# A change to a kernel

A Trainium2 kernel in Tile for eight cores. Each change is traced through the code before it is run; then its result is given, and at the end why.

## The reference

~~~python
import numpy as np
import jax
import jax.numpy as jnp
def _softmax(x, axis=-1):
    return jax.nn.softmax(x, axis=axis)
def _gelu(x):
    return jax.nn.gelu(x, approximate=True)
def _silu(x):
    return jax.nn.silu(x)
def _sigmoid(x):
    return jax.nn.sigmoid(x)
def _layernorm(x, axis=-1, eps=1e-05):
    m = jnp.mean(x, axis=axis, keepdims=True)
    v = jnp.var(x, axis=axis, keepdims=True)
    return (x - m) / jnp.sqrt(v + eps)
def _scatter_add(tgt, idx, src, axis=0):
    return tgt.at[idx].add(src)
def _segment_sum(src, seg, n):
    return jax.ops.segment_sum(src, seg, n)
kernel_name = 'mk_macaron_d1_jaxref_r4_4761e6'
def setup_float32(seed: int=0):
    np.random.seed(seed)
    _w = jnp.asarray
    def _L0_attn_setup():
        import jax, jax.numpy as jnp
        import numpy as np
        H = 256
        B_SZ = 4
        L = 512
        key = jax.random.key(0)
        ks = jax.random.split(key, 7)
        s_in = 1.0 / np.sqrt(H)
        x = jax.random.normal(ks[0], (B_SZ, L, H), dtype=jnp.float32)
        W_proj = jax.random.uniform(ks[1], (4 * H, H), minval=-s_in, maxval=s_in, dtype=jnp.float32)
        W_delta = jax.random.uniform(ks[2], (H, H), minval=-s_in, maxval=s_in, dtype=jnp.float32)
        b_delta = jax.random.uniform(ks[3], (H,), minval=-s_in, maxval=s_in, dtype=jnp.float32)
        A = 0.02 * jax.random.normal(ks[4], (1, 1, H), dtype=jnp.float32)
        Bp = 0.02 * jax.random.normal(ks[5], (1, H, 1), dtype=jnp.float32)
        D = jnp.ones((1,), dtype=jnp.float32)
        return {'x': x, 'W_proj': W_proj, 'A': A, 'Bp': Bp, 'D': D, 'W_delta': W_delta, 'b_delta': b_delta}
    _L0_attn_in = _L0_attn_setup()
    def _L0_ffn_setup():
        import math
        import jax, jax.numpy as jnp
        import numpy as np
        CAPACITY_FACTOR = 1.25
        key = jax.random.key(0)
        ks = jax.random.split(key, 5)
        B, S, H, F, E = (4, 1024, 256, 256, 32)
        scale_in = 1.0 / math.sqrt(H)
        scale_mid = 1.0 / math.sqrt(F)
        return {'x': jax.random.normal(ks[0], (B, S, H), dtype=jnp.float32), 'w_router': jax.random.normal(ks[1], (H, E), dtype=jnp.float32) * scale_in, 'w_gate': jax.random.normal(ks[2], (E, H, F), dtype=jnp.float32) * scale_in, 'w_up': jax.random.normal(ks[3], (E, H, F), dtype=jnp.float32) * scale_in, 'w_down': jax.random.normal(ks[4], (E, F, H), dtype=jnp.float32) * scale_mid}
    _L0_ffn_in = _L0_ffn_setup()
    _d = {'L0_attn_x': _L0_attn_in['x'], 'L0_attn_W_proj': _L0_attn_in['W_proj'], 'L0_attn_A': _L0_attn_in['A'], 'L0_attn_Bp': _L0_attn_in['Bp'], 'L0_attn_D': _L0_attn_in['D'], 'L0_attn_W_delta': _L0_attn_in['W_delta'], 'L0_attn_b_delta': _L0_attn_in['b_delta'], 'L0_ffn_w_router': _L0_ffn_in['w_router'], 'L0_ffn_w_gate': _L0_ffn_in['w_gate'], 'L0_ffn_w_up': _L0_ffn_in['w_up'], 'L0_ffn_w_down': _L0_ffn_in['w_down']}
    _x0 = _d['L0_attn_x']
    _d['L0_attn_x'] = jax.random.normal(jax.random.fold_in(jax.random.key(0), 1), (8, 2048, 256), dtype=_x0.dtype)
    del _x0
    return _d
def reference_float32(L0_attn_x, L0_attn_W_proj, L0_attn_A, L0_attn_Bp, L0_attn_D, L0_attn_W_delta, L0_attn_b_delta, L0_ffn_w_router, L0_ffn_w_gate, L0_ffn_w_up, L0_ffn_w_down):
    def _L0_attn_ref(x, W_proj, A, Bp, D, W_delta, b_delta):
        import jax, jax.numpy as jnp
        import numpy as np
        H = 256
        B_SZ = 4
        L = 512
        h = x.shape[-1]
        proj = x @ W_proj.T
        delta, Bs, Cs, residual = jnp.split(proj, 4, axis=-1)
        delta = jax.nn.softplus(delta @ W_delta.T + b_delta)
        A1 = A[0, 0]
        B1 = Bp[0, :, 0]
        dA = jnp.exp(delta * A1) * B1
        dB = jnp.cumsum(delta * B1, axis=1)
        uC = jnp.sum(x * Cs, axis=1, keepdims=True)
        Csum = jnp.sum(Cs, axis=1, keepdims=True)
        y = dA * uC + dB * Csum
        return y + residual * D
    def _L0_ffn_ref(x, w_router, w_gate, w_up, w_down):
        import math
        import jax, jax.numpy as jnp
        import numpy as np
        CAPACITY_FACTOR = 1.25
        B, S, H = x.shape
        E = w_gate.shape[0]
        T = B * S
        C = int(math.ceil(CAPACITY_FACTOR * T / E))
        xt = x.reshape(T, H)
        logits = xt @ w_router
        probs = jax.nn.softmax(logits, axis=-1)
        top1 = jnp.argmax(probs, axis=-1)
        gate = jnp.take_along_axis(probs, top1[:, None], axis=1)[:, 0]
        onehot = jax.nn.one_hot(top1, E, dtype=jnp.int32)
        pos = jnp.cumsum(onehot, axis=0)[jnp.arange(T), top1] - 1
        accepted = pos < C
        slot = jnp.where(accepted, top1 * C + pos, E * C)
        buf = jnp.zeros((E * C + 1, H), dtype=x.dtype).at[slot].set(xt)
        buf = buf[:E * C].reshape(E, C, H)
        g = jnp.einsum('ech,ehf->ecf', buf, w_gate)
        u = jnp.einsum('ech,ehf->ecf', buf, w_up)
        y = jnp.einsum('ecf,efh->ech', jax.nn.silu(g) * u, w_down)
        out_tok = y.reshape(E * C, H)[jnp.clip(slot, 0, E * C - 1)]
        out_tok = jnp.where(accepted[:, None], out_tok * gate[:, None], 0.0)
        return (xt + out_tok).reshape(B, S, H)
    x = L0_attn_x
    x = x + 0.5 * _L0_ffn_ref(_layernorm(x, axis=-1), L0_ffn_w_router, L0_ffn_w_gate, L0_ffn_w_up, L0_ffn_w_down)
    x = x + _L0_attn_ref(_layernorm(x, axis=-1), L0_attn_W_proj, L0_attn_A, L0_attn_Bp, L0_attn_D, L0_attn_W_delta, L0_attn_b_delta)
    x = x + 0.5 * _L0_ffn_ref(_layernorm(x, axis=-1), L0_ffn_w_router, L0_ffn_w_gate, L0_ffn_w_up, L0_ffn_w_down)
    return x
_drawn_inputs = setup_float32
def setup_float32(seed=0):
    import zlib
    import numpy as np
    out = dict(_drawn_inputs(seed))
    spreads = {}
    factors = {}
    for name, (base, spread) in spreads.items():
        noise = np.random.default_rng([zlib.crc32(name.encode()), seed]).standard_normal(out[name].shape)
        drawn = base * np.exp(spread * noise) if base else spread * noise
        out[name] = jnp.asarray(drawn.astype(out[name].dtype))
    for name, factor in factors.items():
        out[name] = (out[name] * factor).astype(out[name].dtype)
    return out
def setup_inputs():
    return {k: jnp.asarray(v).astype(jnp.bfloat16) for k, v in setup_float32(0).items()}
def reference(**inputs):
    out = reference_float32(**{k: v.astype(jnp.float32) for k, v in inputs.items()})
    return jax.tree.map(lambda v: v.astype(jnp.bfloat16), out)
~~~

## The kernel

This version passes the check below. Parts that the changes do not touch are left out, as marked.

~~~python
import contextlib
import numpy as np
from concourse import mybir, bass
from concourse.libnrt import (
    PhysicalAddress,
    get_dma_mask_from_physical,
    logical_to_physical_core_id,
)
dt = mybir.dt
AF = mybir.ActivationFunctionType
ALU = mybir.AluOpType
AX = mybir.AxisListType
P, H, E, NT, L = 128, 256, 32, 16, 2048
NG, GT = 4, 4
CAP = 640
OV = 15
NB = 48
EPS = 1e-5
F32, BF, I32 = dt.float32, dt.bfloat16, dt.int32
# ... lines 20 to 22 left out
class K:
    pass
LNEXP = "natural_log_exp_and_others"
def load_consts(k):
    nc, cp = k.nc, k.cp
    ident = np.eye(P, dtype=np.float32)
    tri = np.triu(np.ones((P, P), np.float32), 1)
    rev = np.tile((E - np.arange(E)).astype(np.float32), (P, 1))
    pidx = np.arange(P, dtype=np.float32)[:, None]
    oio = np.tile(np.arange(OV, dtype=np.float32), (P, 1))
    eio = np.tile(np.arange(E, dtype=np.float32), (P, 1))
    packed = np.concatenate([ident, tri, rev, pidx, oio, eio], 1)
# ... lines 35 to 39 left out
    k.pidx = ct[:, 2 * P + E : 2 * P + E + 1]
    q = 2 * P + E + 1
    k.oio = ct[:, q : q + OV]
    k.eio = ct[:, q + OV : q + OV + E]
# ... lines 44 to 47 left out
    k.ones = cp.tile([P, 512], BF, name="ones")
    nc.vector.memset(k.ones[:], 1.0)
# ... lines 50 to 55 left out
    before = np.zeros((8, P, 8), np.float32)
# ... lines 57 to 59 left out
    k.before = cp.tile([P, 8], F32, name="before")
    pid = nc.sync.partition_id()
    nc.sync.dma_start(
        out=k.before[:],
        in_=btab[bass.ds(pid, 1), :, :].rearrange("a p r -> (a p) r"),
# ... lines 65 to 70 left out
def sp_dma(k, out, in_):
    d = k.nc.sync.dma_start(out=out, in_=in_)
    if k.sp_last is not None:
        after(k, d, k.sp_last)
    k.sp_last = d
def load_expert_weights(k, q):
    for e0 in (4 * q, 4 * q + 2):
        es = slice(e0, e0 + 2)
        for kk in range(2):
            rows = slice(kk * P, (kk + 1) * P)
            for s, name in ((2 * kk, "L0_ffn_w_gate"), (2 * kk + 1, "L0_ffn_w_up"), (4 + kk, "L0_ffn_w_down")):
                sp_dma(k, k.W[:, es, s, :], k.ins[name][es, rows, :].rearrange("e p f -> p e f"))
def load_blocks(k, f, q):
    xrows = f.xbuf[:, :].rearrange("(e r) h -> r e h", r=L)
    if q == 0:
        f.xbs = [k.sp.tile([P, 16, H], BF, name=n) for n in ("xlT", "dl")]
    sp_dma(k, f.xbs[q // 4][:, 4 * (q % 4) : 4 * (q % 4) + 4, :], xrows[0:P, 4 * q : 4 * q + 4, :])
def after(k, inst, prev):
    k.tc.add_manual_dep(
        inst.ins,
        prev.ins.name,
        mybir.DependencyInfo(mybir.DependencyClass.NoSync, mybir.DependencyReason.DATA),
        reason="phase order",
    )
def layernorm_group(k, src, g, dst, f=None):
    nc, sp = k.nc, k.sp
    st = sp.tile([P, GT, 6], F32, name="ln_st")
    mv = sp.tile([P, GT, 2], F32, name="ln_mv")
    for j in range(GT):
        nc.vector.bn_stats(st[:, j, :], src[:, g * GT + j, :])
# ... lines 101 to 103 left out
    if f is None:
        nc.vector.tensor_scalar(ve[:], mv[:, :, 1], EPS, None, ALU.add)
        k.pows.append(nc.gpsimd.tensor_tensor(rstd[:], ve[:], k.nhalf[:], ALU.pow))
    else:
        ln = nc.scalar.activation(ve[:], mv[:, :, 1], AF.Ln, bias=k.eps[:])
        if k.behind is not None:
            after(k, ln, k.behind)
        nc.scalar.activation(rstd[:], ve[:], AF.Exp, scale=-0.5)
    nb = sp.tile([P, GT], F32, name="ln_nb")
    nc.vector.scalar_tensor_tensor(nb[:], mv[:, :, 0], -1.0, rstd[:], ALU.mult, ALU.mult)
    for j in range(GT):
        if j:
            nc.scalar.activation(
                dst[:, g * GT + j, 0:H],
                src[:, g * GT + j, :],
                AF.Identity,
                bias=nb[:, j : j + 1],
                scale=rstd[:, j : j + 1],
            )
        else:
            nc.vector.tensor_scalar(
                dst[:, g * GT + j, 0:H],
                src[:, g * GT + j, :],
                rstd[:, j : j + 1],
                nb[:, j : j + 1],
                ALU.mult,
                ALU.add,
            )
    if f is not None:
        ts = slice(g * GT, (g + 1) * GT)
        nc.vector.tensor_scalar(f.hs[:, ts], rstd[:], 0.5, 1.0, ALU.mult, ALU.add)
        nc.vector.tensor_scalar(f.hb[:, ts], nb[:], 0.5, None, ALU.mult)
def transpose_group(k, src, g, dst):
    nc = k.nc
    tp = k.pp.tile([P, 2, GT, P], BF, name="pA")
    for kk in range(2):
        for j in range(GT):
            nc.tensor.transpose(tp[:, kk, j, :], src[:, g * GT + j, kk * P : (kk + 1) * P], k.ident[:])
    nc.scalar.copy(dst, tp[:].rearrange("p k j t -> p k (j t)"))
def ffn_front_group(k, f, g):
    nc, sp = k.nc, k.sp
    layernorm_group(k, f.src, g, f.xn, f)
    xnT = sp.tile([P, 2, GT * P], BF, name="xnT")
    transpose_group(k, f.xn, g, xnT[:])
    lg = k.pp.tile([P, GT, E], F32, name="pB")
    for j in range(GT):
        for kk in range(2):
            nc.tensor.matmul(
                lg[:, j, :], lhsT=xnT[:, kk, j * P : (j + 1) * P], rhs=k.wr[:, kk, :], start=kk == 0, stop=kk == 1
            )
    ts = slice(g * GT, (g + 1) * GT)
    mx = sp.tile([P, GT], F32, name="mx")
    nc.vector.tensor_reduce(mx[:], lg[:], AX.X, ALU.max)
    nc.vector.tensor_tensor(f.ds[:, ts, :], lg[:], mx[:].unsqueeze(2).to_broadcast([P, GT, E]), ALU.subtract)
    sc = sp.tile([P, GT, E], F32, name="sc")
    revb = k.rev.unsqueeze(1).to_broadcast([P, GT, E])
    nc.vector.scalar_tensor_tensor(sc[:], f.ds[:, ts, :], 0.0, revb, ALU.is_equal, ALU.mult)
    nc.vector.tensor_reduce(f.fi[:, ts], sc[:], AX.X, ALU.max)
    nc.vector.tensor_tensor(
        f.oh[:, ts, :], revb, f.fi[:, ts].unsqueeze(2).to_broadcast([P, GT, E]), ALU.is_equal
    )
    rk = k.pp.tile([P, GT, E], F32, name="pC")
    oh = f.oh
    t0 = g * GT
    nc.tensor.matmul(
        rk[:].rearrange("p j e -> p (j e)"),
        lhsT=k.ident[:],
        rhs=k.zero[:],
# ... lines 172 to 178 stand in the diff
            rhs=oh[:, t, :].unsqueeze(1).to_broadcast([P, GT, E]),
            start=False,
            stop=False,
            skip_group_check=True,
        )
    for j in range(1, GT):
        for jj in range(j):
            nc.tensor.matmul(
                rk[:, j, :],
                lhsT=k.ones[:, 0:P],
                rhs=oh[:, t0 + jj, :],
                start=False,
                stop=False,
                skip_group_check=True,
            )
    nc.tensor.matmul(
        rk[:].rearrange("p j e -> p (j e)"),
        lhsT=k.tri[:],
        rhs=oh[:, ts, :].rearrange("p j e -> p (j e)"),
        start=False,
        stop=True,
    )
    rs = sp.tile([P, GT, E], F32, name="rs")
    nc.vector.tensor_tensor(rs[:], rk[:], oh[:, ts, :], ALU.mult)
# ... lines 203 to 209 stand in the diff
            out_offset=bass.IndirectOffsetOnAxis(ap=f.ri[:, t0 + j : t0 + j + 1], axis=0),
            in_=f.xn[:, t0 + j, :],
            in_offset=None,
        )
        key = f"scatter{f.i}"
        k.tc.declare_no_dep(sc_i.ins, group=key, reason="each token has a row of its own")
        k.tc.add_to_no_dep_group(key, sc_i.ins)
def ffn_probs(k, f):
    nc, sp = k.nc, k.sp
    ex = sp.tile([P, NT, E], F32, name="sel")
    f.ex_last = nc.scalar.activation(ex[:], f.ds[:], AF.Exp)
    se = sp.tile([P, NT], F32, name="se")
    nc.vector.tensor_reduce(se[:], ex[:], AX.X, ALU.add)
    f.gt = sp.tile([P, NT], F32, name="gt")
# ... lines 224 to 238 stand in the diff
    nc, sp = k.nc, k.sp
    prv = sp.tile([P, 8, E], F32, name="prv")
    nc.vector.tensor_tensor(prv[:], f.every[:], k.before[:].unsqueeze(2).to_broadcast([P, 8, E]), ALU.mult)
    prior = sp.tile([P, E], F32, name="prior")
# ... lines 243 to 254 stand in the diff
    nc.vector.tensor_scalar(nb[:], c2[:], -float(f.skip), 0.0, ALU.add, ALU.max)
    cum = sp.tile([P, E], F32, name="cum")
    nc.vector.tensor_tensor_scan(cum[:], k.ones[:, 0:E], nb[:], 0.0, ALU.mult, ALU.add)
    bb = sp.tile([P, E], F32, name=f"bb{f.i}")
    nc.vector.tensor_tensor(bb[:], cum[:], nb[:], ALU.subtract)
    f.tot = sp.tile([P, 1], I32, name=f"tot{f.i}")
    nc.vector.tensor_copy(f.tot[:], cum[:, E - 1 : E])
    def col(name):
        return sp.tile([P, 1], F32, name=name)
    done, eo, bo, no = sp.tile([P, E], F32, name="done"), col("eo"), col("bo"), col("no")
    nc.vector.scalar_tensor_tensor(done[:], cum[:], k.pidx, k.ones[:, 0:E], ALU.is_le, ALU.mult, accum_out=eo[:])
# ... lines 266 to 281 stand in the diff
        dgv[:],
        k.ident[:, 0:NB].unsqueeze(1).to_broadcast([P, 3, NB]),
        vals[:].unsqueeze(2).to_broadcast([P, 3, NB]),
        ALU.mult,
    )
    mp = k.pp.tile([P, 3, NB], F32, name="pB")
    nc.tensor.matmul(
        mp[:].rearrange("p a o -> p (a o)"),
        lhsT=k.ones[:, 0:P],
        rhs=dgv[:].rearrange("p a o -> p (a o)"),
        start=True,
        stop=True,
    )
    f.oe = sp.tile([P, NB], I32, name=f"oe{f.i}")
    nc.vector.tensor_copy(f.oe[:], mp[:, 0, :])
    i1 = sp.tile([P, NB], F32, name="i1")
    nc.vector.tensor_scalar(i1[:], mp[:, 2, :], k.pidx, None, ALU.min)
    i2 = sp.tile([P, NB], F32, name="i2")
    nc.vector.scalar_tensor_tensor(i2[:], mp[:, 1, :], float(P), i1[:], ALU.mult, ALU.add)
    f.orow = sp.tile([P, NB], I32, name=f"orow{f.i}")
    nc.vector.scalar_tensor_tensor(f.orow[:], mp[:, 0, :], float(L), i2[:], ALU.mult, ALU.add)
    f.bb = bb
# ... lines 304 to 337 stand in the diff
    yos = [sp.tile([P, 16, H], BF, name=n) for n in ("cs", "xl")]
    for q in range(8):
        xb = f.xbs[q // 4][:, 4 * (q % 4) : 4 * (q % 4) + 4, :]
        yo = yos[q // 4][:, 4 * (q % 4) : 4 * (q % 4) + 4, :]
        for hf in range(2):
            e0 = 4 * q + 2 * hf
            tp = k.pp.tile([P, 2, 2, P], BF, name="pA")
            for b in range(2):
                for kk in range(2):
                    nc.tensor.transpose(tp[:, kk, b, :], xb[:, 2 * hf + b, kk * P : (kk + 1) * P], k.ident[:])
            xT = sp.tile([P, 2, 2, P], BF, name="xT")
            nc.vector.tensor_copy(xT[:], tp[:])
            gp = k.pp.tile([P, 2, 2, P], F32, name="pB")
            up = k.pp.tile([P, 2, 2, P], F32, name="pC")
            for dst, s in ((gp, 0), (up, 1)):
                for b in range(2):
                    for j in range(2):
                        for kk in range(2):
                            nc.tensor.matmul(
                                dst[:, b, j, :],
                                lhsT=W[:, e0 + b, 2 * kk + s, j * P : (j + 1) * P],
                                rhs=xT[:, kk, b, :],
# ... lines 360 to 362 left out
            si = sp.tile([P, 2, 2, P], BF, name="si")
            nc.scalar.activation(si[:], gp[:], AF.Silu)
            hT = sp.tile([P, 2, 2, P], BF, name="hT")
            nc.vector.tensor_tensor(hT[:], up[:], si[:], ALU.mult)
            yp = k.pp.tile([P, 2, H], F32, name="pD")
            for b in range(2):
                for j in range(2):
                    nc.tensor.matmul(
                        yp[:, b, :], lhsT=hT[:, b, j, :], rhs=W[:, e0 + b, 4 + j, :], start=j == 0, stop=j == 1
                    )
            ev = nc.scalar.copy(yo[:, 2 * hf : 2 * hf + 2, :], yp[:])
        nc.sync.dma_start(out=yrows[:, 4 * q : 4 * q + 4, :], in_=yo)
        if q % 2 == 1:
            ts = slice(q // 2 * GT, (q // 2 + 1) * GT)
            for t in range(ts.start, ts.stop):
                bs = nc.gpsimd.tensor_scalar(
                    f.base[:, t, :], f.src[:, t, :], f.hs[:, t : t + 1], f.hb[:, t : t + 1], ALU.mult, ALU.add
                )
                k.tc.add_manual_dep(
                    bs.ins,
                    ev.ins.name,
# ... lines 384 to 403 stand in the diff
            out_offset=None,
            in_=f.xbuf[:, :],
            in_offset=bass.IndirectOffsetOnAxis(ap=f.orow[:, o : o + 1], axis=0),
        )
    def first(o):
        tp = k.pp.tile([P, 2, P], BF, name="pA")
        for kk in range(2):
            nc.tensor.transpose(tp[:, kk, :], xb[o][:, kk * P : (kk + 1) * P], k.ident[:])
# ... lines 412 to 417 stand in the diff
                gu[:],
                lhsT=xT[o][:, kk, :],
                rhs=W[:, bass.ds(ev[o], 1), 2 * kk : 2 * kk + 2, :].rearrange("p a c f -> p (a c) f"),
                start=kk == 0,
                stop=kk == 1,
            )
        si = sp.tile([P, H], BF, name="si")
        nc.scalar.activation(si[:], gu[:, 0, :], AF.Silu)
        hh[o] = sp.tile([P, H], BF, name="hho")
        nc.vector.tensor_tensor(hh[o][:], gu[:, 1, :], si[:], ALU.mult)
    def third(o):
        tp2 = k.pp.tile([P, 2, P], BF, name="pC")
        for kk in range(2):
            nc.tensor.transpose(tp2[:, kk, :], hh[o][:, kk * P : (kk + 1) * P], k.ident[:])
        hT = sp.tile([P, 2, P], BF, name="hT")
        nc.scalar.copy(hT[:], tp2[:])
        yp = k.pp.tile([P, H], F32, name="pD")
        for j in range(2):
            nc.tensor.matmul(
                yp[:],
                lhsT=hT[:, j, :],
                rhs=W[:, bass.ds(ev[o], 1), 4 + j, :].rearrange("p a f -> p (a f)"),
# ... lines 440 to 449 stand in the diff
        head(o)
    for i in range(m + 2):
        if i < m:
            first(todo[i])
        if 0 <= i - 1 < m:
            second(todo[i - 1])
        if 0 <= i - 2 < m:
# ... lines 457 to 485 stand in the diff
    nc, sp, cp, ins = k.nc, k.sp, k.cp, k.ins
    wp = ins["L0_attn_W_proj"]
    wall = sp.tile([P, 6, H], BF, name="cs")
    for i, r0 in enumerate((0, 512, 768)):
        nc.scalar.dma_start(
            out=wall[:, 2 * i : 2 * i + 2, :], in_=wp[r0 : r0 + H, :].rearrange("(c p) h -> p c h", p=P)
        )
    wd = sp.tile([P, 2, H], BF, name="dl")
    nc.scalar.dma_start(out=wd[:], in_=ins["L0_attn_W_delta"].rearrange("(c p) h -> p c h", p=P))
    vecs = sp.tile([P, 3, 2], BF, name="vecs")
    with nc.allow_non_contiguous_dma(reason="256-element vectors"):
        nc.scalar.dma_start(out=vecs[:, 0, :], in_=ins["L0_attn_A"].rearrange("a b (c p) -> p (a b c)", p=P))
        nc.scalar.dma_start(out=vecs[:, 1, :], in_=ins["L0_attn_Bp"].rearrange("a (c p) b -> p (a b c)", p=P))
        nc.scalar.dma_start(out=vecs[:, 2, :], in_=ins["L0_attn_b_delta"].rearrange("(c p) -> p c", p=P))
        dv = sp.tile([P, 1], BF, name="dv")
        nc.scalar.dma_start(out=dv[:], in_=ins["L0_attn_D"][:].unsqueeze(0).to_broadcast([P, 1]))
    k.vec = cp.tile([P, 3, 2], F32, name="vec")
    nc.vector.tensor_copy(k.vec[:], vecs[:])
    dvf = sp.tile([P, 1], F32, name="dvf")
    nc.vector.tensor_copy(dvf[:], dv[:])
    def tr(src):
        tp = k.pp.tile([P, 2, H], BF, name="pA")
        for c in range(2):
            for kk in range(2):
                nc.tensor.transpose(tp[:, kk, c * P : (c + 1) * P], src[:, c, kk * P : (kk + 1) * P], k.ident[:])
        return tp
    tp = tr(wd)
    wdT = sp.tile([P, 2, H], BF, name="xlT")
    nc.vector.tensor_copy(wdT[:], tp[:])
    tp = tr(wall[:, 2:4, :])
    k.wcT = cp.tile([P, 2, H], BF, name="wcT")
    nc.vector.tensor_copy(k.wcT[:], tp[:])
    k.wc = cp.tile([P, 2, H], BF, name="wc")
    nc.vector.tensor_copy(k.wc[:], wall[:, 2:4, :])
    tp = tr(wall[:, 4:6, :])
    k.wrT = cp.tile([P, 2, H], BF, name="wrT")
    nc.vector.tensor_scalar(k.wrT[:], tp[:], dvf[:], None, ALU.mult)
    wf = k.pp.tile([P, 2, H], F32, name="pB")
# ... lines 524 to 528 left out
    k.wfT = cp.tile([P, 2, H], BF, name="wfT")
    nc.vector.tensor_copy(k.wfT[:], wf[:])
def attn_front_group(k, a, g):
    nc, sp = k.nc, k.sp
    layernorm_group(k, k.res, g, a.xl)
    transpose_group(k, a.xl, g, a.xlT[:, :, g * 512 : (g + 1) * 512])
    for c in range(2):
        for j in range(GT):
            t = g * GT + j
            nc.tensor.matmul(
                a.G[c][:, 0 : H + 1],
                lhsT=a.xl[:, t, c * P : (c + 1) * P],
                rhs=a.xl[:, t, 0 : H + 1],
                start=t == 0,
                stop=t == NT - 1,
            )
    for c in range(2):
        z = k.pp.tile([P, 512], F32, name="pB")
        for kk in range(2):
            nc.tensor.matmul(
                z[:],
                lhsT=k.wfT[:, kk, c * P : (c + 1) * P],
                rhs=a.xlT[:, kk, g * 512 : (g + 1) * 512],
# ... lines 552 to 554 left out
        part = sp.tile([P, 1], F32, name="dsum")
        a.softplus = nc.scalar.activation(
            a.dl[:, c, g * 512 : (g + 1) * 512],
            z[:],
            AF.Softplus,
            bias=k.vec[:, 2, c : c + 1],
            accum_out=part[:],
        )
        if g + 1 < NG:
# ... lines 564 to 566 left out
        if g == 0:
            a.last[c] = part[:]
        else:
            tot = sp.tile([P, 1], F32, name="dtot")
            nc.vector.tensor_tensor(tot[:], a.last[c], part[:], ALU.add)
            a.last[c] = tot[:]
def attn_scan(k, a, g, c):
    k.nc.vector.tensor_tensor_scan(
        a.cs[:, c, g * 512 : (g + 1) * 512],
        k.ones[:, 0:512],
        a.dl[:, c, g * 512 : (g + 1) * 512],
        0.0 if g == 0 else (a.last if g + 1 < NG else a.end)[c],
        ALU.mult,
        ALU.add,
    )
def attn_middle(k, a):
    nc, sp = k.nc, k.sp
    a.ex = sp.tile([P, 2, L], BF, name="x")
    pre = nc.scalar.preload_act_table_set(LNEXP)
    after(k, pre, a.softplus)
    for lo, hi in ((0, 512), (512, 1024), (1024, L)):
        for c in range(2):
            k.behind = nc.scalar.activation(
                a.ex[:, c, lo:hi], a.dl[:, c, lo:hi], AF.Exp, scale=k.vec[:, 0, c : c + 1]
            )
            after(k, k.behind, pre)
    s = sp.tile([P, 2], F32, name="ssum")
    uc = sp.tile([P, 2], F32, name="uc")
    junk = sp.tile([P, H], F32, name="prv")
    for c in range(2):
        nc.vector.tensor_copy(s[:, c : c + 1], a.G[c][:, H : H + 1])
    for c in range(2):
        nc.vector.scalar_tensor_tensor(
            junk[:], a.G[c][:, 0:H], 1.0, k.wc[:, c, :], ALU.mult, ALU.mult, accum_out=uc[:, c : c + 1]
# ... lines 601 to 603 left out
    nc.vector.tensor_tensor(sh[:, 1, :], s[:], sh[:, 0, :], ALU.subtract)
    cp_ = k.pp.tile([P, 2], F32, name="pD")
# ... lines 606 to 615 left out
    sc = sp.tile([P, 2, 2], F32, name="scal")
    nc.vector.tensor_tensor(sc[:, 0, :], uc[:], k.vec[:, 1, :], ALU.mult)
    nc.vector.tensor_tensor(sc[:, 1, :], cp_[:], k.vec[:, 1, :], ALU.mult)
    a.dg = sp.tile([P, 2, 2, P], BF, name="dg")
    for w in range(2):
        for c in range(2):
            nc.vector.tensor_scalar(a.dg[:, w, c, :], k.identf, sc[:, w, c : c + 1], None, ALU.mult)
    for c in range(2):
        attn_scan(k, a, NG - 1, c)
def attn_out_tile(k, a, t):
    nc = k.nc
    o = k.pp.tile([P, H], F32, name="pD")
    cols = slice(t * P, (t + 1) * P)
    nc.tensor.matmul(o[:], lhsT=a.xlT[:, 0, cols], rhs=k.wrT[:, 0, :], start=True, stop=False)
    for c in range(2):
        hc = slice(c * P, (c + 1) * P)
        for w, src in enumerate((a.ex, a.cs)):
            nc.tensor.matmul(
                o[:, hc], lhsT=src[:, c, cols], rhs=a.dg[:, w, c, :], start=False, stop=False, skip_group_check=True
            )
    nc.tensor.matmul(
# ... lines 637 to 643 stand in the diff
        first = arm.logical - me
# ... lines 645 to 667 stand in the diff
    f.xn = sp.tile([P, NT, H], BF, name="xn")
    f.ds = sp.tile([P, NT, E], F32, name="ds")
    f.oh = sp.tile([P, NT, E], BF, name="oh")
    f.fi = sp.tile([P, NT], F32, name="fi")
    f.rank = sp.tile([P, NT], F32, name="rank")
    f.ri = sp.tile([P, NT], I32, name=f"ri{i}")
# ... lines 674 to 679 stand in the diff
    k = K()
    k.nc, k.tc, k.ins = nc, tc, ins
    out = outs[0]
    with (
        tc.sbuf_pool(name="const", bufs=1) as cp,
# ... lines 685 to 691 stand in the diff
            rot = {
                "xb", "yo", "xT", "si", "hT", "xbo", "xTo", "sio", "hho", "hTo", "yoo", "yg",
                "ln_st", "ln_nb", "ln_hs", "ln_hb", "ln_mv", "ln_ve", "ln_rstd", "mx", "sc", "rs", "row", "ri",
            }
            seen = 0
            def tile(self, shape, dtype, name):
                if name in ("dsum", "dtot"):
                    SP.seen += 1
                    name = f"{name}{SP.seen}"
                return (sp2 if name in self.rot else sp1).tile(shape, dtype, name=name)
        k.cp, k.sp, k.pp, k.yg, k.yo4 = cp, SP(), pp, yg, yo4
        k.sp_last = None
        x = sp1.tile([P, NT, H], BF, name="x")
        xsrc = ins["L0_attn_x"][0].rearrange("(t p) h -> p t h", p=P)
        for g in range(NG):
            sp_dma(k, x[:, g * GT : (g + 1) * GT, :], xsrc[:, g * GT : (g + 1) * GT, :])
        k.xbuf = nc.dram_tensor("xbuf", [E * L, H], BF)
        k.ybuf = nc.dram_tensor("ybuf", [(E + OV) * P, H], BF)
        nc.scalar.preload_act_table_set(LNEXP)
        load_consts(k)
        zt = sp1.tile([P, 8, H], BF, name="xl")
        nc.vector.memset(zt[:], 0.0)
        for q in range(4):
            sp_dma(k, k.xbuf[:, :].rearrange("(e r) h -> r e h", r=L)[0:P, 8 * q : 8 * q + 8, :], zt[:])
        k.W = cp.tile([P, E, 6, H], BF, name="W")
# ... lines 717 to 723 stand in the diff
        for q in range(5):
            load_expert_weights(k, q)
        for q in range(4):
            load_blocks(k, f1, q)
        for q in range(5, 8):
            load_expert_weights(k, q)
            if q < 7:
# ... lines 731 to 743 stand in the diff
        a.xlT = sp1.tile([P, 2, L], BF, name="xlT")
        a.dl = sp1.tile([P, 2, L], BF, name="dl")
        a.cs = sp1.tile([P, 2, L], BF, name="cs")
        a.last, a.end = [None, None], [None, None]
        a.G = [k.pp.tile([P, 512], F32, name="pC") for _ in range(2)]
        for g in range(NG):
            if g == 0:
# ... lines 751 to 785 stand in the diff
~~~

## The check

Each version is built for the chip and then run in the instruction-level simulator with its race detector on. The run must end, and the outputs must be finite and agree with the reference within bounds. A version can fail by a data race, a semaphore race, a deadlock, NaN or inf, wrong values, a read of memory that it has not written, or a refusal by the build. The simulator fills memory that was never written with NaN and refuses most reads of bytes that still belong to an earlier tile. Tile gives a tile its slot at its first write; tiles of one tag take their slots in the order in which the code first writes them, while other ready work may be reordered; a deadlock over slots is found when the kernel is built.

## Change 1, to the kernel above

~~~diff
--- before.py
+++ after.py
@@ -172,7 +172,7 @@
         start=True,
         stop=False,
     )
-    for t in range(t0):
+    for t in range(f.part(g), t0):
         nc.tensor.matmul(
             rk[:],
             lhsT=k.ones[:, 0:P],
@@ -203,7 +203,7 @@
     nc.vector.tensor_reduce(f.rank[:, ts], rs[:], AX.X, ALU.add)
     row = sp.tile([P, GT], F32, name="row")
     nc.vector.scalar_tensor_tensor(row[:], f.fi[:, ts], -float(L), f.rank[:, ts], ALU.mult, ALU.add)
-    nc.vector.tensor_scalar(f.ri[:, ts], row[:], float(E * L), None, ALU.add)
+    nc.vector.tensor_scalar(f.ri[:, ts], row[:], float(E * L + f.part(g) * P), None, ALU.add)
     for j in range(GT):
         sc_i = nc.gpsimd.indirect_dma_start(
             out=f.xbuf[:, :],
@@ -224,15 +224,25 @@
     nc.vector.reciprocal(f.gt[:], se[:])
 def ffn_counts(k, f):
     nc, sp = k.nc, k.sp
-    cnt = sp.tile([P, E], F32, name="cnt")
-    cps = k.pp.tile([P, E], F32, name="pB")
-    for t in range(NT):
-        nc.tensor.matmul(cps[:], lhsT=k.ones[:, 0:P], rhs=f.oh[:, t, :], start=t == 0, stop=t == NT - 1)
-    nc.vector.tensor_copy(cnt[:], cps[:])
-    f.cnt = cnt
+    np_ = len(f.parts)
+    f.cnt = sp.tile([P, np_, E], F32, name=f"cnt{f.i}")
+    cps = k.pp.tile([P, np_, E], F32, name="pB")
+    for i, p in enumerate(f.parts):
+        for t in range(p.t0, p.t1):
+            nc.tensor.matmul(
+                cps[:, i, :], lhsT=k.ones[:, 0:P], rhs=f.oh[:, t, :], start=t == p.t0, stop=t == p.t1 - 1
+            )
+    nc.vector.tensor_copy(f.cnt[:], cps[:])
+    for i, p in enumerate(f.parts):
+        p.cnt = f.cnt[:, i, :]
+    tot = f.cnt[:, 0, :]
+    if np_ > 1:
+        both = sp.tile([P, E], F32, name="cntsum")
+        nc.vector.tensor_tensor(both[:], f.cnt[:, 0, :], f.cnt[:, 1, :], ALU.add)
+        tot = both[:]
     every = sp.tile([P, 8, E], F32, name="every")
     with k.tc.collective(replica_groups=[list(range(8))], shared_outs=[every[:]], sems=1) as cc:
-        inc = cc.remote_dma_broadcast_einops(every[:], cnt[:], remote_sem=cc.sems[0], repeat="R p e -> S p R e")
+        inc = cc.remote_dma_broadcast_einops(every[:], tot, remote_sem=cc.sems[0], repeat="R p e -> S p R e")
         cc.wait_inc(cc.sems[0], inc, acquire=[every[:]])
     f.every = every
 def ffn_accept(k, f):
@@ -243,12 +253,15 @@
     nc.vector.tensor_reduce(prior[:], prv[:].rearrange("p r e -> p e r"), AX.X, ALU.add)
     room = sp.tile([P, E], F32, name="room")
     nc.vector.tensor_scalar(room[:], prior[:], -1.0, float(CAP), ALU.mult, ALU.add)
-    f.na = sp.tile([P, E], F32, name=f"na{f.i}")
-    nc.vector.scalar_tensor_tensor(f.na[:], room[:], 0.0, f.cnt[:], ALU.max, ALU.min)
+    for i, p in enumerate(f.parts):
+        if i:
+            nc.vector.tensor_tensor(room[:], room[:], f.parts[i - 1].cnt, ALU.subtract)
+        p.na = sp.tile([P, E], F32, name=f"na{p.i}")
+        nc.vector.scalar_tensor_tensor(p.na[:], room[:], 0.0, p.cnt, ALU.max, ALU.min)
 def ffn_map(k, f, na):
     nc, sp = k.nc, k.sp
     c1 = sp.tile([P, E], I32, name="c1")
-    nc.vector.tensor_scalar(c1[:], na[:], 127.0, None, ALU.add)
+    nc.vector.tensor_scalar(c1[:], na, 127.0, None, ALU.add)
     c2 = sp.tile([P, E], I32, name="c2")
     nc.vector.tensor_scalar(c2[:], c1[:], 7, None, ALU.arith_shift_right)
     nb = sp.tile([P, E], F32, name="nb")
@@ -266,16 +279,16 @@
     dm = sp.tile([P, E], F32, name="dm")
     nc.vector.scalar_tensor_tensor(dm[:], done[:], 1.0, nb[:], ALU.mult, ALU.mult, accum_out=bo[:])
     dn = sp.tile([P, E], F32, name="dn")
-    nc.vector.scalar_tensor_tensor(dn[:], k.eio, eo[:], na[:], ALU.is_equal, ALU.mult, accum_out=no[:])
+    nc.vector.scalar_tensor_tensor(dn[:], k.eio, eo[:], na, ALU.is_equal, ALU.mult, accum_out=no[:])
     jo = col("jo")
-    nc.vector.tensor_scalar(jo[:], k.pidx, bo[:], float(f.skip), ALU.subtract, ALU.add)
+    nc.vector.tensor_scalar(jo[:], k.pidx, bo[:], float(f.skip + f.t0), ALU.subtract, ALU.add)
     vals = sp.tile([P, 3], F32, name="vals")
     nc.vector.scalar_tensor_tensor(vals[:, 0:1], eo[:], float(E), eo[:], ALU.is_lt, ALU.mult)
     nc.vector.scalar_tensor_tensor(vals[:, 1:2], eo[:], float(E), jo[:], ALU.is_lt, ALU.mult)
     lm = col("lm")
     nc.vector.scalar_tensor_tensor(lm[:], vals[:, 1:2], -float(P), no[:], ALU.mult, ALU.add)
     lm2 = col("lm2")
-    nc.vector.tensor_scalar(lm2[:], lm[:], -1.0, 0.0, ALU.add, ALU.max)
+    nc.vector.tensor_scalar(lm2[:], lm[:], f.t0 * P - 1.0, 0.0, ALU.add, ALU.max)
     nc.vector.tensor_scalar(vals[:, 2:3], lm2[:], 127.0, None, ALU.min)
     dgv = sp.tile([P, 3, NB], BF, name="dgv")
     nc.vector.tensor_tensor(
@@ -304,34 +317,34 @@
 def ffn_slot_tiles(k, f):
     f.slot = k.sp.tile([P, NT], I32, name=f"slot{f.i}")
     f.gate = k.sp.tile([P, NT], F32, name=f"gate{f.i}")
-def ffn_slots(k, f):
-    nc, sp = k.nc, k.sp
-    ohf = f.oh
+def ffn_slots(k, f, p):
+    nc, sp = k.nc, k.sp
+    ts = slice(p.t0, p.t1)
+    n = p.t1 - p.t0
     def pick(v, name):
         sel = sp.tile([P, NT, E], F32, name="sel")
-        nc.vector.tensor_tensor(sel[:], ohf[:], v[:].unsqueeze(1).to_broadcast([P, NT, E]), ALU.mult)
+        nc.vector.tensor_tensor(sel[:, ts, :], f.oh[:, ts, :], v[:].unsqueeze(1).to_broadcast([P, n, E]), ALU.mult)
         o = sp.tile([P, NT], F32, name=name)
-        nc.vector.tensor_reduce(o[:], sel[:], AX.X, ALU.add)
-        return o
-    nt = pick(f.na, "nt")
-    ob = pick(f.bb, "ob")
-    acc = sp.tile([P, NT], F32, name="acc")
-    nc.vector.tensor_tensor(acc[:], f.rank[:], nt[:], ALU.is_lt)
-    b = sp.tile([P, NT], F32, name="sb")
-    nc.vector.tensor_scalar(b[:], ob[:], float(P), float(P * (E - 1) * f.skip), ALU.mult, ALU.add)
+        nc.vector.tensor_reduce(o[:, ts], sel[:, ts, :], AX.X, ALU.add)
+        return o[:, ts]
+    nt = pick(p.na, "nt")
+    ob = pick(p.bb, "ob")
+    acc = sp.tile([P, NT], F32, name="acc")[:, ts]
+    nc.vector.tensor_tensor(acc, f.rank[:, ts], nt, ALU.is_lt)
+    b = sp.tile([P, NT], F32, name="sb")[:, ts]
+    nc.vector.tensor_scalar(b, ob, float(P), float(P * (E - 1) * f.skip), ALU.mult, ALU.add)
     if f.skip:
-        first = sp.tile([P, NT], F32, name="first")
-        nc.vector.tensor_scalar(first[:], f.rank[:], float(P), None, ALU.is_lt)
-        a = sp.tile([P, NT], F32, name="sa")
-        nc.vector.tensor_scalar(a[:], f.fi[:], -float(P), float(P * E), ALU.mult, ALU.add)
-        d = sp.tile([P, NT], F32, name="sd")
-        nc.vector.tensor_tensor(d[:], a[:], b[:], ALU.subtract)
-        nc.vector.tensor_tensor(d[:], d[:], first[:], ALU.mult)
-        nc.vector.tensor_tensor(b[:], d[:], b[:], ALU.add)
-    nc.vector.tensor_tensor(b[:], b[:], f.rank[:], ALU.add)
-    nc.vector.tensor_tensor(f.slot[:], b[:], acc[:], ALU.mult)
-    gt = f.gt
-    nc.vector.scalar_tensor_tensor(f.gate[:], acc[:], 0.5, gt[:], ALU.mult, ALU.mult)
+        first = sp.tile([P, NT], F32, name="first")[:, ts]
+        nc.vector.tensor_scalar(first, f.rank[:, ts], float(P), None, ALU.is_lt)
+        a = sp.tile([P, NT], F32, name="sa")[:, ts]
+        nc.vector.tensor_scalar(a, f.fi[:, ts], -float(P), float(P * E), ALU.mult, ALU.add)
+        d = sp.tile([P, NT], F32, name="sd")[:, ts]
+        nc.vector.tensor_tensor(d, a, b, ALU.subtract)
+        nc.vector.tensor_tensor(d, d, first, ALU.mult)
+        nc.vector.tensor_tensor(b, d, b, ALU.add)
+    nc.vector.tensor_tensor(b, b, f.rank[:, ts], ALU.add)
+    nc.vector.tensor_tensor(f.slot[:, ts], b, acc, ALU.mult)
+    nc.vector.scalar_tensor_tensor(f.gate[:, ts], acc, 0.5, f.gt[:, ts], ALU.mult, ALU.mult)
 def ffn_experts(k, f):
     nc, sp, W = k.nc, k.sp, k.W
     yrows = f.ybuf[:, :].rearrange("(b p) h -> p b h", p=P)
@@ -384,20 +397,21 @@
                     mybir.DependencyInfo(mybir.DependencyClass.NoSync, mybir.DependencyReason.DATA),
                     reason="phase order",
                 )
+def blocks_total(k, f):
+    return k.nc.values_load(f.tot[0:1, 0:1], min_val=0, max_val=f.most)
 def ffn_blocks(k, f, few, more, also=None):
-    n = k.nc.values_load(f.tot[0:1, 0:1], min_val=0, max_val=E + OV)
+    n = f.n
     with k.tc.If(n > few) as cmp:
         blocks_unit(k, f, range(0, more), also)
         with k.tc.If(n > more):
-            blocks_unit(k, f, range(more, OV if f.skip else E + OV))
+            blocks_unit(k, f, range(more, f.most))
     if few:
         with cmp.Else():
             blocks_unit(k, f, range(0, few), also)
 def blocks_unit(k, f, todo, also=None):
     nc, sp, W = k.nc, k.sp, k.W
-    ev, xb, xT, hh = {}, {}, {}, {}
+    ev, xb, xT, hh, y4 = {}, {}, {}, {}, {}
     def head(o):
-        ev[o] = nc.tensor.value_load(f.oe[0:1, o : o + 1], min_val=0, max_val=E - 1)
         xb[o] = k.yg.tile([P, H], BF, name="yg")
         nc.gpsimd.indirect_dma_start(
             out=xb[o][:],
@@ -412,6 +426,7 @@
         xT[o] = sp.tile([P, 2, P], BF, name="xT")
         nc.vector.tensor_copy(xT[o][:], tp[:])
     def second(o):
+        ev[o] = nc.tensor.value_load(f.oe[0:1, o : o + 1], min_val=0, max_val=E - 1)
         gu = k.pp.tile([P, 2, H], F32, name="pB")
         for kk in range(2):
             nc.tensor.matmul(
@@ -440,10 +455,20 @@
                 start=j == 0,
                 stop=j == 1,
             )
-        yo = k.yo4.tile([P, H], BF, name="yo4")
-        nc.vector.tensor_copy(yo[:], yp[:])
-        row = (E * f.skip + o) * P
-        (nc.gpsimd if f.skip else nc.sync).dma_start(out=f.ybuf[row : row + P, :], in_=yo[:])
+        if f.four:
+            if o % 4 == 0:
+                y4[o // 4] = k.yo4.tile([P, 4, H], BF, name="yo4")
+            nc.vector.tensor_copy(y4[o // 4][:, o % 4, :], yp[:])
+        else:
+            yo = k.yo4.tile([P, 4, H], BF, name="yo4")
+            nc.vector.tensor_copy(yo[:, 0, :], yp[:])
+            row = (E * f.skip + o) * P
+            nc.gpsimd.dma_start(out=f.ybuf[row : row + P, :], in_=yo[:, 0, :])
+    def store(o):
+        q = o // 4
+        nc.scalar.dma_start(
+            out=f.ybuf[4 * q * P : 4 * (q + 1) * P, :].rearrange("(b p) h -> p b h", p=P), in_=y4[q][:]
+        )
     todo = list(todo)
     m, ahead = len(todo), 6
     for o in todo[:ahead]:
@@ -457,29 +482,33 @@
             third(todo[i - 2])
         if i + ahead < m:
             head(todo[i + ahead])
+        if f.four and i >= 3 and todo[i - 3] % 4 == 3:
+            store(todo[i - 3])
         if i == 2 and also is not None:
             also()
+    if f.four:
+        store(todo[m - 1])
 def ffn_gather_group(k, f, g):
     f.yg = getattr(f, "yg", {})
+    ybuf = f.ybuf if len(f.parts) == 1 else f.parts[g // 2].ybuf
     for t in range(g * GT, (g + 1) * GT):
         f.yg[t] = k.yg.tile([P, H], BF, name="yg")
         ld = k.nc.gpsimd.indirect_dma_start(
             out=f.yg[t][:],
             out_offset=None,
-            in_=f.ybuf[:, :],
+            in_=ybuf[:, :],
             in_offset=bass.IndirectOffsetOnAxis(ap=f.slot[:, t : t + 1], axis=0),
         )
         if f.skip and g > 1:
             after(k, ld, k.pows[g - 2])
-def ffn_combine_group(k, f, g, dst, make_base):
-    nc = k.nc
+def ffn_base_tile(k, f, t, dst):
+    k.f3base = k.nc.scalar.activation(
+        dst, f.src[:, t, :], AF.Identity, bias=f.hb[:, t : t + 1], scale=f.hs[:, t : t + 1]
+    )
+    return k.f3base
+def ffn_combine_group(k, f, g, dst):
     for t in range(g * GT, (g + 1) * GT):
-        if make_base:
-            bs = nc.scalar.activation(
-                f.base[:, t, :], f.src[:, t, :], AF.Identity, bias=f.hb[:, t : t + 1], scale=f.hs[:, t : t + 1]
-            )
-            after(k, bs, f.ex_last)
-        nc.vector.scalar_tensor_tensor(
+        k.nc.vector.scalar_tensor_tensor(
             dst(t), f.yg[t][:], f.gate[:, t : t + 1], f.base[:, t, :], ALU.mult, ALU.add
         )
 def attn_weights(k):
@@ -637,7 +666,7 @@
         o[:], lhsT=a.xlT[:, 1, cols], rhs=k.wrT[:, 1, :], start=False, stop=True
     )
     nc.vector.tensor_tensor(k.res[:, t, :], o[:], k.res[:, t, :], ALU.add)
-def send_group(k, cc, g, ot, gath):
+def send_groups(k, cc, groups, ot, place, first_time):
     tc = k.tc
     for arm in tc.SwitchCoreId([ET.Pool], n=256):
         me = arm.logical % 8
@@ -645,23 +674,31 @@
         phys = [logical_to_physical_core_id(first + r, arm.node_id_4, trn_type="TRN2") for r in range(8)]
         masks = [get_dma_mask_from_physical(phys[r], phys[0]) for r in range(8)]
         if me == 0:
-            if g == 0:
+            if first_time:
                 cc.wait_entry_barrier(synchronizes=k.shared)
-            for r in range(1, 8):
-                cc.wait_inc(cc.sems[7 * g + r - 1], popcount(masks[r]), acquire=[gath[r - 1][:, :]])
+            for g in groups:
+                for r in range(1, 8):
+                    cc.wait_inc(cc.sems[7 * g + r - 1], popcount(masks[r]), acquire=[place[g, r]])
         else:
             pa = PhysicalAddress.from_phys(phys[0])
-            cc.remote_dma(
-                out_ap=gath[me - 1][:, :].rearrange("(t p) h -> p t h", p=P),
-                in_ap=ot[:, g * GT : (g + 1) * GT, :],
-                remote_sem=cc.sems[7 * g + me - 1],
-                pid=pa.pnc,
-                routing_id=pa.rid,
-                dma_engine_mask=masks[me],
-            )
+            for g in groups:
+                cc.remote_dma(
+                    out_ap=place[g, me],
+                    in_ap=ot[:, g * GT : (g + 1) * GT, :],
+                    remote_sem=cc.sems[7 * g + me - 1],
+                    pid=pa.pnc,
+                    routing_id=pa.rid,
+                    dma_engine_mask=masks[me],
+                )
+def store_group(k, out, g, ot, place, queues):
+    nc = k.nc
+    rows = slice(g * GT * P, (g + 1) * GT * P)
+    for r in range(8):
+        src = place[g, r] if r else ot[:, g * GT : (g + 1) * GT, :]
+        queues[r // 4 % len(queues)].dma_start(out=out[r, rows, :].rearrange("(t p) h -> p t h", p=P), in_=src)
 def popcount(m):
     return bin(m).count("1")
-def make_ffn(k, i, skip, src, base):
+def make_ffn(k, i, skip, src, base, np_):
     f = K()
     nc, sp = k.nc, k.sp
     f.i, f.skip, f.src, f.base = i, skip, src, base
@@ -674,6 +711,17 @@
     f.hs = sp.tile([P, NT], F32, name="hs")
     f.hb = sp.tile([P, NT], F32, name="hb")
     f.xbuf, f.ybuf = k.xbuf, k.ybuf
+    nt = NT // np_
+    f.part = lambda g: g * GT // nt * nt
+    f.parts = []
+    for j in range(np_):
+        p = K()
+        p.i, p.skip, p.four, p.t0, p.t1 = f"{i}{j}", skip, not skip and j == 0, j * nt, (j + 1) * nt
+        p.most = OV if skip else E + nt * P // P
+        p.xbuf, p.ybuf = k.xbuf, k.ybuf
+        if j:
+            p.ybuf = nc.dram_tensor(f"ybuf{j}", [p.most * P, H], BF)
+        f.parts.append(p)
     return f
 def kernel(tc, ins, outs):
     nc = tc.nc
@@ -685,7 +733,7 @@
         tc.sbuf_pool(name="work", bufs=1) as sp1,
         tc.sbuf_pool(name="rot", bufs=2) as sp2,
         tc.sbuf_pool(name="gathered", bufs=8) as yg,
-        tc.sbuf_pool(name="results", bufs=8) as yo4,
+        tc.sbuf_pool(name="results", bufs=2) as yo4,
         tc.tile_pool(name="psum", bufs=2, space=bass.MemoryType.PSUM) as pp,
     ):
         class SP:
@@ -717,7 +765,8 @@
         k.res = sp1.tile([P, NT, H], F32, name="res")
         k.behind = None
         k.pows = []
-        f1 = make_ffn(k, 1, 1, x, k.res)
+        f1 = make_ffn(k, 1, 1, x, k.res, 1)
+        (f1p,) = f1.parts
         for g in range(NG):
             ffn_front_group(k, f1, g)
         attn_weights(k)
@@ -731,13 +780,14 @@
                 load_blocks(k, f1, 2 * q - 6)
                 load_blocks(k, f1, 2 * q - 5)
         ffn_counts(k, f1)
-        ffn_map(k, f1, f1.cnt)
-        ffn_blocks(k, f1, 0, 4)
+        ffn_map(k, f1p, f1p.cnt)
+        f1p.n = blocks_total(k, f1p)
+        ffn_blocks(k, f1p, 0, 4)
         ffn_probs(k, f1)
         ffn_experts(k, f1)
         ffn_accept(k, f1)
         ffn_slot_tiles(k, f1)
-        ffn_slots(k, f1)
+        ffn_slots(k, f1, f1p)
         a = K()
         a.xl = sp1.tile([P, NT, H + 2], BF, name="xl")
         nc.vector.memset(a.xl[:, :, H : H + 2], 1.0)
@@ -751,35 +801,59 @@
                 ffn_gather_group(k, f1, 0)
             if g + 1 < NG:
                 ffn_gather_group(k, f1, g + 1)
-            ffn_combine_group(k, f1, g, lambda t: k.res[:, t, :], False)
+            ffn_combine_group(k, f1, g, lambda t: k.res[:, t, :])
             attn_front_group(k, a, g)
         attn_middle(k, a)
-        f3 = make_ffn(k, 3, 0, k.res, k.res)
+        f3 = make_ffn(k, 3, 0, k.res, k.res, 2)
+        fa, fb = f3.parts
+        ot = sp1.tile([P, NT, H], BF, name="xl")
         for g in range(NG):
             for j in range(GT):
                 attn_out_tile(k, a, g * GT + j)
             ffn_front_group(k, f3, g)
         ffn_counts(k, f3)
         ffn_probs(k, f3)
+        for t in range(fb.t0, fb.t1):
+            ffn_base_tile(k, f3, t, ot[:, t, :])
         ffn_accept(k, f3)
-        ffn_map(k, f3, f3.na)
+        ffn_map(k, fb, fb.na[:])
+        ffn_map(k, fa, fa.na[:])
+        for t in range(fa.t0, fa.t1):
+            ffn_base_tile(k, f3, t, f3.base[:, t, :])
         ffn_slot_tiles(k, f3)
-        ffn_blocks(k, f3, 8, 16, lambda: ffn_slots(k, f3))
-        ot = sp1.tile([P, NT, H], BF, name="xl")
-        gath = [[nc.dram_tensor(f"gath{g}_{r}", [GT * P, H], BF) for r in range(1, 8)] for g in range(NG)]
-        k.shared = [t[:, :] for row in gath for t in row]
+        fb.n = blocks_total(k, fb)
+        fa.n = blocks_total(k, fa)
         pid = nc.partition_id()
-        with tc.collective(replica_groups=[list(range(8))], shared_outs=k.shared, sems=7 * NG) as cc:
+        early = [sp1.tile([P, 4, GT, H], BF, name=n) for n in ("x", "xlT", "cs", "dl")]
+        late = nc.dram_tensor("gath", [12, P, GT, H], BF)
+        place = {}
+        for i in range(4 * 7):
+            g, r = 3 - i // 7, 1 + i % 7
+            place[g, r] = early[i // 4][:, i % 4, :, :] if i < 16 else late[i - 16]
+        k.shared = [t[:] for t in early] + [late[:, :, :, :]]
+        def emit(t):
+            return ot[:, t, :]
+        with tc.collective(
+            replica_groups=[list(range(8))], shared_outs=k.shared, sems=28, stream="result"
+        ) as cc:
+            with tc.If(fb.n > 0):
+                blocks_unit(k, fb, range(0, 4), lambda: ffn_slots(k, f3, fb))
+                with tc.If(fb.n > 4):
+                    blocks_unit(k, fb, range(4, fb.most))
+                for g in (2, 3):
+                    ffn_gather_group(k, f3, g)
+                    for t in range(g * GT, (g + 1) * GT):
+                        ffn_base_tile(k, f3, t, f3.base[:, t, :])
+                    ffn_combine_group(k, f3, g, emit)
+            send_groups(k, cc, (3, 2), ot, place, True)
+            with tc.If(pid == 0):
+                for g in (3, 2):
+                    store_group(k, out, g, ot, place, [nc.sync])
+            ffn_blocks(k, fa, 8, 16, lambda: ffn_slots(k, f3, fa))
             ffn_gather_group(k, f3, 0)
-            for g in range(NG):
-                if g + 1 < NG:
-                    ffn_gather_group(k, f3, g + 1)
-                ffn_combine_group(k, f3, g, lambda t: ot[:, t, :], True)
-                send_group(k, cc, g, ot, gath[g])
-                rows = slice(g * GT * P, (g + 1) * GT * P)
+            ffn_gather_group(k, f3, 1)
+            for g in (0, 1):
+                ffn_combine_group(k, f3, g, emit)
+                send_groups(k, cc, (g,), ot, place, False)
                 with tc.If(pid == 0):
-                    nc.sync.dma_start(
-                        out=out[0, rows, :].rearrange("(t p) h -> p t h", p=P), in_=ot[:, g * GT : (g + 1) * GT, :]
-                    )
-                    for r in range(1, 8):
-                        (nc.sync if r < 4 else nc.scalar).dma_start(out=out[r, rows, :], in_=gath[g][r - 1][:, :])
+                    store_group(k, out, g, ot, place, [nc.sync, nc.scalar])
~~~

### Trace

1. Hunks in diff order.
- `ffn_front_group`: rank loop starts at `f.part(g)`; the scatter row gains `f.part(g) * P`.
- `ffn_counts`: counts per part in one "pB" bank; the total is broadcast.
- `ffn_accept`: `na` per part.
- `ffn_map`: `na` becomes an AP; `t0` enters `jo` and `lm2`.
- `ffn_slots`: works on columns `ts`.
- `ffn_blocks`/`blocks_unit`: the count is preloaded, `value_load` moves to `second`, and stores go four at a time from `yo4`.
- Gather, base and combine: split, with a `ybuf` per part.
- `send_groups`/`store_group`: destinations become `place[g, r]`.
- `make_ffn`: parts, `ybuf1`. Pool "results" goes from 8 to 2 buffers.
- Main: `early` tiles under tags x, xlT, cs, dl; DRAM `late`; part B runs first under an `If`.

2. Rank and rows. For f3, `nt` = 8. `f.part` gives 0, 4//8*8 = 0, 8, 12//8*8 = 8. At g=2 the loop `range(8, 8)` is empty, but the zero matmul with `start=True` has already opened the bank and the tri matmul closes it. At g=3, tiles 8..11 are added. Rows are e*2048 + 1024 + rank, with rank at most 1023, so at most e*2048 + 2047. They do not overlap part A or the next expert. f1 has `nt` = 16, so part is 0 throughout. Closed.

3. Counts. `cps` is [P,2,32] F32, 256 bytes in one bank. Does the second part's `start=t == p.t0` harm the first? The Trainium skill's PSUM page says that `first_mm` clears written bits over the bank, not data. Part 0's matmuls are all issued before part 1's start, so its sums stay. `tensor_copy` then reads both, and all 64 columns have been written. With one part, `tot = f.cnt[:, 0, :]`; with two, `both` is written by an add before the broadcast.

4. Accept. Room is 640 - prior for part A, then minus `f.parts[0].cnt` for part B. `na` = min(max(room,0), cnt). A token of B has position prior + cntA + rankB, and the test `rank < nt` matches position < 640. If one expert takes all 1024 tokens of part A on core 0, room for B is -384 and `na` is 0, as it should be.

5. Map for `fb`. With t0 = 8, `jo` = j + 8 and `lm` = no - 128(j+8). Then `lm2` adds `8*128 - 1.0` = 1023, giving no - 128j - 1, the last valid row of the block. Row = e*2048 + 128(j+8) + min(lm2, p), which matches the scatter base. With no=200, j=1: lm2 = 71, so rows 1152..1223 of the expert, all scattered.

What does an unused block (eo = 32) give? `vals[:, 0]` and `vals[:, 1]` are 0, no = 0 and lm2 = 1023, clipped to 127. It therefore reads rows 0..127 of expert 0, which `zt` zeroed for every expert. No unwritten row is read. The bf16 values in `dgv` are at most 127, hence exact.

6. Bounds. `fb.most` = 32 + 8 = 40. The largest block sum over 1024 tokens and 32 experts is 39, below NB = 48. `ybuf1` has 40*128 rows; fa's last block ends at row 40*128, below 47*128. f1p has `most` = 15: the sum of max(ceil(c/128)-1, 0) over 2048 tokens is at most 15. So `values_load` limits hold.

7. Four-block stores. fa todo lists are range(0,16), range(16,40) and range(0,8), all multiples of four. At i=2, `third(0)` allocates y4[0]; at i=5, `third(3)` fills its last column; at i=6, `third(4)` allocates y4[1], then `store(3)` runs since todo[3] % 4 == 3. At i=10, `third(8)` needs slot 0, whose store was issued at i=6. The last trip i=m+1 looks at todo[m-2], and `store(todo[m-1])` after the loop covers the final four. Two buffers suffice with no cycle. fb and f1p have `four` False and write only `yo[:, 0, :]`, then read only that. The pool is 2*2048 bytes against 8*512, equal.

8. `ev[o]` moved. Head no longer sets it; `second(o)` sets it before its matmuls, and `third(o)`, one trip later, reads it. `first(o)` uses only `xb`. Closed.

9. The yg pool, 8 buffers. In the code's order six heads are outstanding, with one more written after each `first(i)`. In the fb `If`, group 2 gathers four and combines, then group 3 does. At the end, groups 0 and 1 gather eight together, exactly the pool. Closed.

10. Slots by columns. `sel`, `nt`, `ob`, `acc` and `sb` are written and read on `ts` alone. `f.slot` columns 8..15 are written by `also` inside `If(fb.n > 0)`, and their only readers, gathers 2 and 3, sit in the same `If`. Columns 0..7 are written in both arms of fa's `If`. A rejected token has slot 0 and gate 0; row 0 of `ybuf1` is stored by block 0 in that `If`, and row 0 of `ybuf` by the fa blocks in either arm, so the product is finite.

11. Base and result. For tiles 8..15, `ffn_base_tile(k, f3, t, ot[:, t, :])` fills `ot` before the `If`, so with fb.n = 0 the send reads written data, and it equals the residual result. In the `If`, base is written over `k.res`, whose value is still raw for those tiles, so the affine is applied once. Tiles 0..7 are converted once outside. `hs` and `hb` were set in the front. `ot` takes tag "xl"; a.xl's last readers were the G matmuls and transposes before `attn_middle`.

12. Receive places. i=0..27 runs g=3 (0..6), g=2 (7..13), g=1 (14..20), g=0 (21..27). i<16 maps to four tiles of four slices; i=16..27 maps to `late[0..11]`. None repeats. Each early tile is 4*4*256*2 = 8192 bytes, the size of a.ex, a.xlT, a.cs and a.dl. Can a peer write while core 0 still reads those? They are `shared_outs`, and the entry barrier names `synchronizes=k.shared`. `every` is an SBUF shared output that is likewise sent without an explicit wait by its sender. How `remote_dma` waits for the receiver is builder code not printed; nothing printed removes the readiness edge. a.ex, a.cs and a.xlT end their reads in `attn_out_tile`, before the collective opens.

13. Semaphores and order. Each `cc.sems[7*g + r - 1]`, 0..27, gets one remote write and one wait; sems=28. Core 0's Pool waits for groups 3 and 2 while peers send after their own fb work without needing core 0's later steps, so no cycle forms. `store_group` reads a place only after its `acquire`, and only under `pid == 0`. Sources are [P,GT,H] and match `"(t p) h -> p t h"`; DRAM to DRAM is plain.

14. Space: new work tiles (second `oe`, `orow`, `bb`, `na`, `cntsum`) add about 1 KiB; the total cannot be formed from the printed code, and the growth is small. New ACT and DVE operands are SBUF, and `cps` is read by VectorE only.

15. No fault found. The riskiest access is the remote write into early tiles that share slots with a.ex, a.xlT, a.cs and a.dl; it is closed by `shared_outs=k.shared`. Residual doubt is the builder's handling of long `If` blocks inside the collective and of sliced acquires. The forecast is a pass.

Verdict before the run: it passes the check (chance of passing: 77 in 100).

### Result

The version passed the check.

## Why change 1 passed

A near version produced NaN or inf:

~~~text
concourse.bass_interp.WorkerFailure: Worker process crashed during simulation: 2 (exit code 1)
Worker 2 raised bass_rust.NonfiniteError: xbuf has 32768 nan elements, 100% of the runs that the gather moves
~~~

From that version to this one:

~~~diff
--- before.py
+++ after.py
@@ -282,5 +282,5 @@
     nc.vector.scalar_tensor_tensor(dn[:], k.eio, eo[:], na, ALU.is_equal, ALU.mult, accum_out=no[:])
     jo = col("jo")
-    nc.vector.tensor_scalar(jo[:], k.pidx, bo[:], float(f.skip), ALU.subtract, ALU.add)
+    nc.vector.tensor_scalar(jo[:], k.pidx, bo[:], float(f.skip + f.t0), ALU.subtract, ALU.add)
     vals = sp.tile([P, 3], F32, name="vals")
     nc.vector.scalar_tensor_tensor(vals[:, 0:1], eo[:], float(E), eo[:], ALU.is_lt, ALU.mult)
@@ -289,5 +289,5 @@
     nc.vector.scalar_tensor_tensor(lm[:], vals[:, 1:2], -float(P), no[:], ALU.mult, ALU.add)
     lm2 = col("lm2")
-    nc.vector.tensor_scalar(lm2[:], lm[:], -1.0, 0.0, ALU.add, ALU.max)
+    nc.vector.tensor_scalar(lm2[:], lm[:], f.t0 * P - 1.0, 0.0, ALU.add, ALU.max)
     nc.vector.tensor_scalar(vals[:, 2:3], lm2[:], 127.0, None, ALU.min)
     dgv = sp.tile([P, 3, NB], BF, name="dgv")
@@ -309,5 +309,5 @@
     nc.vector.tensor_copy(f.oe[:], mp[:, 0, :])
     i1 = sp.tile([P, NB], F32, name="i1")
-    nc.vector.tensor_scalar(i1[:], mp[:, 2, :], k.pidx, float(f.t0 * P), ALU.min, ALU.add)
+    nc.vector.tensor_scalar(i1[:], mp[:, 2, :], k.pidx, None, ALU.min)
     i2 = sp.tile([P, NB], F32, name="i2")
     nc.vector.scalar_tensor_tensor(i2[:], mp[:, 1, :], float(P), i1[:], ALU.mult, ALU.add)
~~~

Adding a second part can break the unused block slots, whose gather still runs. Blocks run in fixed groups (`range(0, 4)` for part B), so slots beyond the real total read whatever `f.orow` holds.

For an unused slot `vals[:, 0:1]`, `vals[:, 1:2]` and `no` are 0. For part B (t0 = 8), `f.t0 * P - 1.0` gives lm2 = 1023, clipped to 127. `i1` is then min(127, p) = p, and the slot reads rows 0..127 of expert 0, which the `zt` stores filled. A used slot has jo = j + 8, so the 1024 reaches it through `vals[:, 1:2]`, masked by `ALU.is_lt`, and lm2 becomes no - 128j - 1.

The near version added `float(f.t0 * P)` in `i1`, after that mask. Its unused slot has lm2 = max(-1, 0) = 0 and reads row 1024 of expert 0 in all 128 partitions. `zt` covers only `[0:P, ...]`; that row is written only if part B sends a token to expert 0, or if the first FFN sent that expert more than 1024. 128 × 256 = 32768 elements, the message's 100%. The message does not name the slot, but used slots read only scattered rows, and the unused slots of the other parts (t0 = 0) read row 0 of expert 0, which `zt` filled. Only an unused slot of part B is left, on a core where nothing had written that row.

The deciding rule, that the simulator fills memory that was never written with NaN, is the check's; the rows come from the code.

On a chip. No chip run of this version is shown, and a pass in the simulator leaves that open.

The trace in hindsight. The forecast was right. Step 5 decided it: unused slots fall back to rows 0..127 of expert 0, "which `zt` zeroed for every expert"; the near run shows what the other placement of the offset meets.

Step 13 is false in "Core 0's Pool waits for groups 3 and 2". Without `block_collective=True`, `cc.wait_inc` executes nothing and holds no engine; core 0's own later reads and writes of the buffers in `acquire=[place[g, r]]` wait for the count. The absence of a cycle survives.

Step 12 left the readiness of the receive buffers partly to unprinted builder code; the pass settles it for the simulator only. Step 14 formed no space total; the build's acceptance settles that.

To carry over. When a block map gains a row offset for a second part, work out the row of an unused slot as well as a used one: an offset added after the mask moves idle gathers off the rows that were zeroed for them.
